# A change to a kernel

A Trainium2 kernel in raw Bass. Each change is traced through the code before it is run; then its result is given, and at the end why.

## The inputs

From the reference program:

~~~python
kernel_name = 'mk_gnn_ffn_d1_gnn_r32_7e50d7'
~~~

The reference program's inputs, by name, type and shape:

~~~text
x: float32 [3125, 256]
src: int32 [50000]
dst: int32 [50000]
L0_gnn_conv_weight: float32 [256, 256]
L0_gnn_conv_bias: float32 [256]
L0_gnn_self_weight: float32 [256, 256]
L0_gnn_bias: float32 [256]
L0_gnn_gamma: float32 [256]
L0_gnn_beta: float32 [256]
L0_ffn_gate_w: float32 [256, 8]
L0_ffn_gate_b: float32 [8]
L0_ffn_w1: float32 [8, 256, 1024]
L0_ffn_b1: float32 [8, 1024]
L0_ffn_w2: float32 [8, 1024, 256]
L0_ffn_b2: float32 [8, 256]
~~~

## The kernel

This version passes the check below. Parts that the changes do not touch are left out, as marked.

~~~python
from contextlib import ExitStack
from math import ceil
import concourse.bass as bass
from concourse import mybir
ALU = mybir.AluOpType
ACT = mybir.ActivationFunctionType
AX_X = mybir.AxisListType.X
F32 = mybir.dt.float32
F32R = mybir.dt.float32r
BF16 = mybir.dt.bfloat16
I32 = mybir.dt.int32
NT = 25
MARGIN = 4
BATCH = 8
DPG = 2
TB = 3
XG = 5
EPS = 1e-5
ROUND = 12582912.0
NOWHERE = 1.0e6
FLT_MAX = 3.4028234663852886e38
CAPACITY_FACTOR = 1.25
INFINITE = 1.0e4
LG = 4
T_BANKS = (5, 6, 7)
TURN = 3
E_BANKS = (4, 1)
L_BANKS = (2, 3)
def gnn_then_moe(nc, x, src, dst, conv_w, conv_b, self_w, self_b, gamma, beta,
                 gate_w, gate_b, w1, b1, w2, b2, out):
    N, D = x.shape
    E = src.shape[0]
    NX, _, F = w1.shape
    NP = N // NT
    NCH = E // NP
    CPT = NCH // NT
    WIN = CPT + 2 * MARGIN
    RING = 2 * CPT
    NB = WIN // BATCH
    KD = D // 128
    KF = F // 128
    CAP = max(1, ceil(CAPACITY_FACTOR * N / NX))
    SLOTS = 512
    SP4 = ceil(CAP / 4)
    SC = 4 * SP4
    TOK, PRB, RES = D, D + 1, D + 4
    ROW = RES + D
    GRP = 100
    NG = NCH // GRP
    HALVES = ((0, KD * F), (KD * F, KD * F + KF * D))
    BN_POOL = (1, 2, 3)
    ROUTES = ((0, 3 * LG), (3 * LG, NT))
    NQ = ceil(NT / LG)
    TX = NT // XG
    DC = NCH // (XG * DPG)
    NDEG = XG * DPG
    def owner(t):
        if t // TX == XG - 1:
            return "dve"
        return "pool" if t // TX >= 1 and t % TX >= 2 else "act"
    def h2_count(who, tiles):
        return sum(owner(t) == who for t in range(tiles))
    assert NT * NP == N and NCH * NP == E and CPT * NT == NCH and SC <= SLOTS
    assert WIN % BATCH == 0 and MARGIN * 2 == BATCH and NT % 2 == 1 and NX % 2 == 0
    table = nc.dram_tensor("message_table", (N, D), F32).ap()
    slots = nc.dram_tensor("dispatched_rows", (NX * SLOTS, ROW), F32).ap()
    with ExitStack() as ctx:
        def sb(name, shape, dt=F32):
            return ctx.enter_context(nc.sbuf_tensor(name, shape, dt))
        def sem(name):
            return ctx.enter_context(nc.semaphore(name))
        FB = 4
        part_a, part_b, part_c, part_d = 52 * 1024, NT * D * FB, RING * D * FB, 12 * 1024
        part_e = 2 * (KD * F + KF * D) * FB
        part_f = (KD * F + KF * D) * FB
        arena_at = ceil(nc.sbuf_base / 32) * 32
        sb("arena", [128, (part_a + part_b + part_c + part_d + part_e + part_f) // FB])
        class Part:
            def __init__(self, start, size):
                self.at, self.end = arena_at + start, arena_at + start + size
            def place(self, name, shape, dt=F32):
                size = 2 if dt == BF16 else 4
                for n in shape[1:]:
                    size *= n
                t = nc.alloc_sbuf_tensor_at(name, shape, dt, offset=self.at)
                self.at += ceil(size / 32) * 32
                assert self.at <= self.end, name
                return t
        starts = [0, part_a, part_a + part_b, part_a + part_b + part_c, part_a + part_b + part_c + part_d,
                  part_a + part_b + part_c + part_d + part_e]
        def part(n):
            return Part(starts[n], (part_a, part_b, part_c, part_d, part_e, part_f)[n])
        XY = part(0).place("XY", [NP, NT, ROW])
        Y = XY[:, :, 0:D]
        X = XY[:, :, RES:ROW]
        Z = part(1).place("Z", [NP, NT, D])
        G = part(2).place("G", [NP, RING, D])
        OH = part(3).place("OH", [NP, WIN, NP])
# ... lines 99 to 109 left out
        p = part(2)
        lgT = p.place("lgT", [NX, 2, LG * NP])
        t8a = p.place("t8a", [NP, NT, NX])
        t8b = p.place("t8b", [NP, NT, NX])
        raw = part(5).place("raw", [128, KD * F + KF * D])
        w_hi, w_lo = [], []
# ... lines 116 to 122 left out
        R = p.place("R", [SP4, 2, 4, D])
# ... lines 124 to 132 left out
        def w1_of(a):
            return a[:, 0:KD * F].rearrange("p (k f) -> p k f", k=KD)
        def w2_of(a):
            return a[:, KD * F:].rearrange("p (k d) -> p k d", k=KF)
        empty = sb("empty", [SP4, 1, ROW])
        ident = sb("ident", [128, 128])
# ... lines 139 to 163 left out
        std = sb("std", [NP, NT])
        rstd = sb("rstd", [NP, NT])
        nmr = sb("nmr", [NP, NT])
        rstd1 = sb("rstd1", [NP, NT])
        sqdeg = sb("sqdeg", [NT, NP])
# ... lines 169 to 175 left out
        bnr = sb("bnr", [NP, 4, D])
        lg = sb("lg", [NP, NT, NX])
        pick = sb("pick", [NP, NT, NX], BF16)
        v25 = sb("v25", [NP, 5, NT])
        slot_i = sb("slot_i", [NP, NT], I32)
        tok_i = sb("tok_i", [SP4, 2, 4], I32)
        PS = ctx.enter_context(nc.psum_tensor("PS", [128, 8, 512], F32))
# ... lines 183 to 215 left out
        out_init = sem("out_init")
        var2_ready, std2_ready, nmr_ready, h2_turned, h2T_ready = (
            sem(s) for s in ("var2_ready", "std2_ready", "nmr_ready", "h2_turned", "h2T_ready"))
        h2_ready = {who: sem(f"h2_ready_{who}") for who in ("act", "pool", "dve")}
        logits_done, logits_copied, logits_turned = (
            sem(s) for s in ("logits_done", "logits_copied", "logits_turned"))
        shifted, exped, picked, counted, slots_ready, probs_ready, scattered = (
            sem(s) for s in ("shifted", "exped", "picked", "counted", "slots_ready", "probs_ready", "scattered"))
        raw_ld = [sem(f"raw_ld{half}") for half in range(2)]
        w_hi_ready, w_lo_ready = sem("w_hi_ready"), sem("w_lo_ready")
# ... lines 226 to 232 left out
        NCONST = 10
        block = ctx.enter_context(nc.Block())
        def one(n):
            return bass.ds(n, 1)
        def hold(eng, s, n):
            eng.wait_ge(s, n)
            eng.sem_inc(passed, 1)
        def past(n):
            return n + 1
        def free(g, k):
            return TX * g + max(0, k - 1)
        @block.sync
        def _(sp):
            def edge_list(a):
                return a.rearrange("(k p j) -> p k j", k=NG, j=NP)
            sp.dma_start(erow[:, 0], edge_list(dst)).then_inc(dst_ld, 16)
            xt = x.rearrange("(t p) d -> p t d", p=NP)
# ... lines 250 to 253 left out
            def weights(e, first=False):
                sources = (w1[one(e)].rearrange("a (k p) f -> p (a k) f", p=128),
                           w2[one(e)].rearrange("a (k p) d -> p (a k) d", p=128))
                for half, (place, source) in enumerate(zip((w1_of(raw), w2_of(raw)), sources)):
                    if not first:
                        sp.wait_ge(w_hi_ready, 2 * e - 1 + half)
                        sp.wait_ge(w_lo_ready, 2 * e - 1 + half)
                    sp.dma_start(place, source).then_inc(raw_ld[half], 16)
            def load_rows(e, b):
                sp.dma_start(R[:, b], slots[bass.ds(e * SLOTS, SC), 0:D]
                             .rearrange("(p j) c -> p j c", j=4)).then_inc(r_ld[b], 16)
            def load_tail(e, b):
                sp.dma_start(tail[:, b], slots[bass.ds(e * SLOTS, SC), D:ROW]
                             .rearrange("(p j) c -> p j c", j=4)).then_inc(tail_ld[b], 16)
            weights(0, True)
            sp.wait_ge(consts, NCONST)
            for e in range(NX):
                sp.dma_start(slots[e * SLOTS:e * SLOTS + SC, :].rearrange("(p j) c -> p j c", j=4),
                             empty[:].to_broadcast([SP4, 4, ROW])).then_inc(empties_stored, 16)
            tt = table.rearrange("(t p) d -> p t d", p=NP)
            for g in range(XG):
# ... lines 275 to 287 left out
            sp.wait_ge(out_init, 16 * XG)
            sp.dma_start(b2row[:], b2.rearrange("(a e) d -> a e d", a=1).to_broadcast([SP4, NX, D])).then_inc(b2_ld, 16)
            def inputs(e, b):
                sp.wait_ge(r_turned, e - 1)
                load_rows(e, b)
                weights(e)
            def tokens(e, i, b):
                sp.wait_ge(y_ready, e - 1)
                load_tail(e, b)
                sp.wait_ge(placed[b], 64 * i)
                sp.sem_inc(yb_free, 1)
# ... lines 299 to 310 left out
        def _(pool):
# ... lines 312 to 344 left out
            pool.tensor_tensor(Y[:, a:z, :], Y[:, a:z, :],
                               dinv[:, a:z].unsqueeze(2).to_broadcast([NP, TX, D]), ALU.mult).then_inc(y_scaled[4], 1)
            pool.wait_ge(table_stored, 16 * XG)
            def gather_half(half, i):
# ... lines 349 to 385 left out
            for n, g in enumerate(BN_POOL):
                piece = Z[:, g * TX:(g + 1) * TX, :]
                pool.tensor_tensor(piece, piece, bnr[:, 2].unsqueeze(1).to_broadcast([NP, TX, D]),
                                   ALU.mult).then_inc(pool_step, 1)
                pool.wait_ge(pool_step, 4 + n)
                pool.tensor_tensor(piece, piece, bnr[:, 3].unsqueeze(1).to_broadcast([NP, TX, D]),
                                   ALU.add).then_inc(bn_part, 1)
            for t in range(NT):
                if owner(t) == "pool":
                    pool.wait_ge(nmr_ready, 2 + t // TX + 1)
                    pool.tensor_scalar(Y[:, t, :], X[:, t, :], rstd[:, t:t + 1], nmr[:, t:t + 1],
                                       ALU.mult, ALU.add).then_inc(h2_ready["pool"], 1)
            for n, (t0, t1) in enumerate(ROUTES):
                pool.wait_ge(slots_ready, n + 1)
                pool.wait_ge(probs_ready, n + 1)
                for who in h2_ready:
                    if h2_count(who, t1) > 0:
                        pool.wait_ge(h2_ready[who], h2_count(who, t1))
                for t in range(t0, t1):
                    if t == 0:
                        pool.wait_ge(empties_stored, 16 * NX)
                    pool.indirect_dma_start(
                        out=slots, out_offset=bass.IndirectOffsetOnAxis(ap=slot_i[:, t:t + 1], axis=0),
                        in_=XY[:, t, :], in_offset=None,
                        bounds_check=NX * SLOTS - 1, oob_is_err=False).then_inc(scattered, 16)
            pool.wait_ge(scattered, 16 * NT)
            pool.wait_ge(out_init, 16 * XG)
            def low_parts(e, b):
                for half, (a, z) in enumerate(HALVES):
                    hold(pool, w_hi_ready, 2 * e + half + 1)
                    pool.tensor_tensor(w_lo[b][:, a:z], raw[:, a:z], w_hi[b][:, a:z].bitcast(F32),
                                       ALU.subtract).then_inc(w_lo_ready, 1)
            def place_rows(e, b):
                hold(pool, y_ready, e + 1)
                for j in range(4):
                    pool.indirect_dma_start(
                        out=out, out_offset=bass.IndirectOffsetOnAxis(ap=tok_i[:, b, j:j + 1], axis=0),
                        in_=yb[:, b, j, :], in_offset=None,
                        bounds_check=N - 1, oob_is_err=False).then_inc(placed[b], 16)
# ... lines 425 to 432 left out
        def _(act):
# ... lines 434 to 436 left out
            for c, v in enumerate((conv_b, self_b, gamma, beta)):
                act.dma_start(rows[:, c], v.rearrange("(a d) -> a d", a=1).to_broadcast([NP, D])).then_inc(rows_ld, 16)
            act.dma_start(wg[:], gate_w.rearrange("(k p) e -> p k e", p=128)).then_inc(gate_ld, 16)
            act.dma_start(gb[:], gate_b.rearrange("(e a) -> e a", a=1)).then_inc(gate_ld, 16)
# ... lines 441 to 448 left out
            def copy_hT(g, k):
                act.wait_ge(h_turned, past(TX * g + k + 1))
                act.wait_ge(xw_done, past(free(g, k)))
                act.activation(hT[:, k % 2], PS[:, 3 + k % 2, 0:KD * NP].rearrange("p (k n) -> p k n", k=KD),
                               ACT.Copy).then_inc(hT_ready, 1)
            def copy_xw(g, k):
                act.wait_ge(xw_done, past(TX * g + k + 1))
                act.activation(Y[:, one(TX * g + k), :].rearrange("p a d -> p (a d)"), PS[0:NP, 5 + k % 2, 0:D],
                               ACT.Copy).then_inc(xw_copied, 1)
# ... lines 458 to 463 left out
            def layernorm(g, first, k):
                act.wait_ge(h_turned, past(TX * (g - 1) + k + 1))
                t = one(first + k)
                act.activation(h5[:, k], X[:, t, :].rearrange("p a d -> p (a d)"), ACT.Identity, bias=nmr[:, t],
                               scale=rstd[:, t]).then_inc(h_ready, 1)
            act.wait_ge(nmr_ready, 1)
            for k in range(TX):
                layernorm(XG, 0, k)
# ... lines 472 to 481 left out
            def stage(i, half, first=False):
                if not first:
                    for s in range(half * CPT, (half + 1) * CPT):
                        act.wait_ge(gathered[s], 16 * i)
                act.activation(idx[:, half * CPT:(half + 1) * CPT],
                               srcT[:, bass.ds(RING * i + half * CPT, CPT)], ACT.Copy).then_inc(idx_staged, 1)
            stage(0, 0, True)
            stage(0, 1, True)
            def copy_self(g, first, k):
                act.wait_ge(xw_done, past(TX * g + k + 1))
                act.activation(Z[:, one(first + k), :].rearrange("p a d -> p (a d)"), PS[0:NP, 5 + k % 2, 0:D],
                               ACT.Copy).then_inc(xw_copied, 1)
            def second_lap(g, first, last=False):
                for k in range(TX):
                    copy_hT(g, k)
                    if k >= 1:
                        copy_self(g, first, k - 1)
                    if not last:
                        layernorm(g + 1, first + TX, k)
                copy_self(g, first, TX - 1)
            with act.Fori(XG, 2 * XG - 1) as g:
                second_lap(g, TX * (g - XG))
            second_lap(2 * XG - 1, NT - TX, last=True)
            def high_parts(e, b):
                for half, (a, z) in enumerate(HALVES):
                    act.wait_ge(raw_ld[half], 16 * (e + 1))
                    act.activation(w_hi[b][:, a:z], raw[:, a:z], ACT.Copy).then_inc(w_hi_ready, 1)
            def square(t, b, done):
                act.wait_ge(dev_ready, t + 1)
                act.activation(dev[:, b, 1], dev[:, b, 0], ACT.Square).then_inc(done, 1)
            def two_squares(i):
                stage(i, 0)
                square(2 * i - 2, 0, squared)
                stage(i, 1)
                square(2 * i - 1, 1, squared)
            two_squares(1)
            act.wait_ge(missed, 1)
            high_parts(0, 0)
            with act.Fori(2, NT // 2) as i:
                two_squares(i)
            stage(NT // 2, 0)
            square(NT - 3, 0, squared)
            square(NT - 2, 1, squared)
            square(NT - 1, 0, squared)
            act.wait_ge(flag_ready, 1)
            late = act.value_load(flag[0:1, 0:1], min_val=0, max_val=E)
            with act.If(late > 0):
                with act.Fori(0, NT) as t:
                    act.wait_ge(fx_dev, t + 1)
                    act.activation(dev[:, 0, 1], dev[:, 0, 0], ACT.Square).then_inc(fx_squared, 1)
            act.wait_ge(bn_scale, 1)
            act.activation(bnr[:, 1], bnr[:, 0], ACT.Sqrt, bias=eps[0:NP, 0:1]).then_inc(bnstd, 1)
            act.wait_ge(gate_ld, 32)
            def copy_h2T(t):
                act.wait_ge(h2_turned, t + 1)
                if t >= TB:
                    act.wait_ge(logits_done, t - TB + 1)
                act.activation(hT[:, t % TB], PS[:, T_BANKS[t % TB], 0:KD * NP].rearrange("p (k n) -> p k n", k=KD),
                               ACT.Copy).then_inc(h2T_ready, 1)
            def copy_logits(q):
                n = min(LG, NT - LG * q)
                act.wait_ge(logits_done, LG * q + n)
                if q >= 2:
                    act.wait_ge(logits_turned, q - 1)
                act.activation(lgT[:, q % 2, 0:n * NP], PS[0:NX, E_BANKS[q % 2], 0:n * NP], ACT.Identity,
                               bias=gb[:]).then_inc(logits_copied, 1)
            def copy_tile(t):
                copy_h2T(t)
                if t % LG == AFTER - 1 and t >= LG:
                    copy_logits(t // LG - 1)
            AFTER = 2
            for g in range(XG):
                act.wait_ge(var2_ready, g + 1)
                act.activation(std[:, g * TX:(g + 1) * TX], mv[:, g * TX:(g + 1) * TX, 1], ACT.Sqrt,
                               bias=eps[0:NP, 0:1]).then_inc(std2_ready, 1)
                if g >= 1:
                    for t in range((g - 1) * TX, g * TX):
                        copy_tile(t)
                if g < XG - 1:
                    act.wait_ge(nmr_ready, 2 + g + 1)
                for t in range(g * TX, (g + 1) * TX):
                    if owner(t) == "act":
                        act.activation(Y[:, t, :], X[:, t, :], ACT.Identity, bias=nmr[:, t:t + 1],
                                       scale=rstd[:, t:t + 1]).then_inc(h2_ready["act"], 1)
            def exp_part(n):
                t0, t1 = ROUTES[n]
                act.wait_ge(shifted, n + 1)
                act.activation(t8b[:, t0:t1], t8a[:, t0:t1], ACT.Exp).then_inc(exped, 1)
            for t in range((XG - 1) * TX, NT):
                copy_tile(t)
                if t == NT - 1 - TURN:
                    exp_part(0)
            for q in range(NQ - 2, NQ):
                copy_logits(q)
            exp_part(1)
            act.wait_ge(b1_ready, 1)
            def high_rows(e):
                act.wait_ge(r_turned, e + 1)
                act.activation(buf_hi[:], PS[:, 0:KD, 0:SC], ACT.Copy).then_inc(buf_hi_ready, 1)
            def hidden(e):
                for f in range(KF):
                    act.wait_ge(hid_done, KF * e + f + 1)
                    act.wait_ge(hid_lo_ready, past(KF * e + f - 1) if f >= 2 else past(KF * e))
                    act.activation(hid[:, f % 2], PS[:, 2 + f % 2, 0:SC], ACT.Relu,
                                   bias=b1c[:, one(KF * e + f)]).then_inc(hid_relu, 1)
                    act.wait_ge(hid_relu, KF * e + f + 1)
                    act.wait_ge(ffn_done, past(e))
                    act.activation(hid_hi[:, f], hid[:, f % 2], ACT.Copy).then_inc(hid_hi_ready, 1)
            high_rows(0)
            act.wait_ge(scattered, 16 * NT)
            act.wait_ge(out_init, 16 * XG)
            hidden(0)
            high_parts(1, 1)
            high_rows(1)
            with act.Fori(1, NX // 2) as i:
                for b in range(2):
                    hidden(2 * i - 1 + b)
                    high_rows(2 * i + b)
                    high_parts(2 * i + b, b)
            hidden(NX - 1)
        @block.tensor
        def _(pe):
            for s in (h_turned, xw_done, ffn_done):
                pe.sem_inc(s, 1)
            pe.sem_inc(deg_counted, DPG)
            pe.wait_ge(ident_ready, 1)
            idn = ident[0:NP, 0:NP]
            def turn_edges(which):
                pe.wait_ge(erow_conv, which + 1)
                for k in range(NG):
                    mm = pe.transpose(PS[0:NP, which, k * GRP:(k + 1) * GRP], erow_f[:, which, k],
                                      ident[0:GRP, 0:GRP])
                mm.then_inc(erow_turned, 1)
            turn_edges(0)
            def turn_h(g, k):
                pe.wait_ge(h_ready, TX * g + k + 1)
                pe.wait_ge(hT_ready, past(free(g, k)))
                for c in range(KD):
                    mm = pe.transpose(PS[:, 3 + k % 2, c * NP:(c + 1) * NP], h5[:, k, c * 128:(c + 1) * 128], idn)
                mm.then_inc(h_turned, 1)
            def times_w(g, k, which):
                pe.wait_ge(hT_ready, past(TX * g + k + 1))
                pe.wait_ge(xw_copied, past(free(g, k)))
                for c in range(KD):
                    mm = pe.matmul(PS[0:NP, 5 + k % 2, 0:D], hT[:, k % 2, c], wcs[:, c, which * D:(which + 1) * D],
                                   start=(c == 0), stop=(c == KD - 1))
                mm.then_inc(xw_done, 1)
            def count(g, b):
                pe.wait_ge(onehot_deg, DPG * g + b + 1)
                for k in range(DC):
                    mm = pe.matmul(PS[0:NT, 2, 0:NP], onq[:, b, :, k], onr[:, b, :, k],
                                   start=False, stop=False, skip_group_check=True)
                mm.then_inc(deg_counted, 1)
# ... lines 635 to 672 left out
            def sum_dev(t, b, ready, stop=False):
                pe.wait_ge(ready, t + 1)
                for c in range(2):
                    mm = pe.matmul(PS[0:NP, 2 + c, 0:D], ones[:], dev[:, b, c], start=False, stop=stop,
                                   skip_group_check=True)
                return mm
            def zero_sums():
                for c in range(2):
                    pe.matmul(PS[0:NP, 2 + c, 0:D], nought[:], rows[:, 0], start=True, stop=False,
                              skip_group_check=True)
# ... lines 683 to 688 left out
            def two_tiles(i):
                aggregate(2 * i, 0, -MARGIN, 0, WIN, i)
                sum_dev(2 * i - 2, 0, squared).then_inc(dev_summed, 1)
                aggregate(2 * i + 1, 1, half, 0, WIN, i)
                sum_dev(2 * i - 1, 1, squared).then_inc(dev_summed, 1)
            two_tiles(1)
            pe.wait_ge(missed, 1)
            pe.matmul(PS[0:1, 7, 0:1], ones[:, 0:1], missing[:], start=True, stop=True).then_inc(missed_sum, 1)
            with pe.Fori(2, NT // 2) as i:
                two_tiles(i)
            aggregate(NT - 1, 0, -MARGIN, 0, CPT + MARGIN, NT // 2)
            sum_dev(NT - 3, 0, squared).then_inc(dev_summed, 1)
            sum_dev(NT - 2, 1, squared).then_inc(dev_summed, 1)
            sum_dev(NT - 1, 0, squared, stop=True).then_inc(dev_summed, 1)
            pe.wait_ge(flag_ready, 1)
            late = pe.value_load(flag[0:1, 0:1], min_val=0, max_val=E)
            with pe.If(late > 0):
                with pe.Fori(0, NCH) as c:
                    with pe.Fori(0, NT) as t:
                        pe.wait_ge(fx_gathered, 16 * (c + 1))
                        pe.wait_ge(fx_onehot, NT * c + t + 1)
                        pe.matmul(PS[0:NP, 4, 0:D], OH[:, 0], G[:, 0, :], start=True, stop=True).then_inc(fx_mm, 1)
                zero_sums()
                with pe.Fori(0, NT) as t:
                    sum_dev(t, 0, fx_squared).then_inc(fx_summed, 1)
            pe.wait_ge(gate_ld, 32)
            def turn_h2(t):
                pe.wait_ge(h2_ready[owner(t)], h2_count(owner(t), t + 1))
                if t >= TB:
                    pe.wait_ge(h2T_ready, t - TB + 1)
                for k in range(KD):
                    mm = pe.transpose(PS[:, T_BANKS[t % TB], k * NP:(k + 1) * NP], Y[:, t, k * 128:(k + 1) * 128], idn)
                mm.then_inc(h2_turned, 1)
            def logits(t):
                q, n = t // LG, t % LG
                pe.wait_ge(h2T_ready, t + 1)
                if n == 0 and q >= 2:
                    pe.wait_ge(logits_copied, q - 1)
                for k in range(KD):
                    mm = pe.matmul(PS[0:NX, E_BANKS[q % 2], n * NP:(n + 1) * NP], wg[:, k], hT[:, t % TB, k],
                                   start=(k == 0), stop=(k == KD - 1))
                mm.then_inc(logits_done, 1)
            def turn_logits(q):
                pe.wait_ge(logits_copied, q + 1)
                for t in range(LG * q, min(NT, LG * (q + 1))):
                    mm = pe.transpose(PS[0:NP, L_BANKS[t >= ROUTES[1][0]], t * NX:(t + 1) * NX],
                                      lgT[:, q % 2, (t % LG) * NP:(t % LG + 1) * NP], ident[0:NX, 0:NX])
                mm.then_inc(logits_turned, 1)
            def count_tokens(n):
                t0, t1 = ROUTES[n]
                pe.wait_ge(picked, n + 1)
                counts = PS[0:NP, 0, 0:NT * NX].rearrange("p (t e) -> p t e", e=NX)
                pe.matmul(counts[:, t0:t1], upper[:], pick[:, t0:t1], start=True, stop=False, skip_group_check=True)
                for t in range(t1 - 1):
                    a = max(t + 1, t0)
                    mm = pe.matmul(counts[:, a:t1], ones_bf[:], pick[:, t].unsqueeze(1).to_broadcast([NP, t1 - a, NX]),
                                   start=False, stop=(t == t1 - 2), skip_group_check=True)
                mm.then_inc(counted, 1)
            for t in range(NT):
                turn_h2(t)
                if t >= TB - 1:
                    done = t - TB + 1
                    logits(done)
                    if done % LG == 2 and done >= LG:
                        turn_logits(done // LG - 1)
                if t == NT - 1 - TURN:
                    count_tokens(0)
            for t in range(NT - TB + 1, NT):
                logits(t)
            for q in range(NQ - 2, NQ):
                turn_logits(q)
            count_tokens(1)
            def turn_rows(e, i, b):
                pe.wait_ge(r_ld[b], 16 * (i + 1))
                for j in range(4):
                    for k in range(KD):
                        mm = pe.transpose(PS[:, k, j * SP4:(j + 1) * SP4], R[:, b, j, k * 128:(k + 1) * 128],
                                          ident[0:SP4, 0:SP4])
                mm.then_inc(r_turned, 1)
            def hidden(e, b):
                pe.wait_ge(buf_hi_ready, e + 1)
                pe.wait_ge(buf_lo_ready, e + 1)
                pe.wait_ge(w_hi_ready, 2 * e + 1)
                pe.wait_ge(w_lo_ready, 2 * e + 1)
                h, l = w1_of(w_hi[b]), w1_of(w_lo[b])
                for f in range(KF):
                    cols = slice(f * 128, (f + 1) * 128)
                    if f >= 2:
                        pe.wait_ge(hid_relu, KF * e + f - 1)
                    for k in range(KD):
                        pe.matmul(PS[:, 2 + f % 2, 0:SC], h[:, k, cols], buf_hi[:, k], start=(k == 0), stop=False)
                        pe.matmul(PS[:, 2 + f % 2, 0:SC], h[:, k, cols], buf_lo[:, k], start=False, stop=False)
                        mm = pe.matmul(PS[:, 2 + f % 2, 0:SC], l[:, k, cols], buf_hi[:, k],
                                       start=False, stop=(k == KD - 1))
                    mm.then_inc(hid_done, 1)
            def results(e, b):
                pe.wait_ge(w_hi_ready, 2 * e + 2)
                pe.wait_ge(w_lo_ready, 2 * e + 2)
                pe.wait_ge(y_copied, past(4 * e))
                h, l = w2_of(w_hi[b]), w2_of(w_lo[b])
                for f in range(KF):
                    pe.wait_ge(hid_lo_ready, past(KF * e + f + 1))
                    for j in range(4):
                        cols = slice(j * SP4, (j + 1) * SP4)
                        o = PS[0:SP4, 4 + j, 0:D]
                        pe.matmul(o, hid_hi[:, f, cols], h[:, f], start=(f == 0), stop=False)
                        pe.matmul(o, hid_hi[:, f, cols], l[:, f], start=False, stop=False)
                        mm = pe.matmul(o, hid_lo[:, f, cols], h[:, f], start=False, stop=(f == KF - 1))
                mm.then_inc(ffn_done, 1)
            turn_rows(0, 0, 0)
            hidden(0, 0)
            turn_rows(1, 0, 1)
            results(0, 0)
            with pe.Fori(1, NX // 2) as i:
                hidden(2 * i - 1, 1)
                turn_rows(2 * i, i, 0)
                results(2 * i - 1, 1)
                hidden(2 * i, 0)
                turn_rows(2 * i + 1, i, 1)
                results(2 * i, 0)
            hidden(NX - 1, 1)
            results(NX - 1, 1)
        @block.vector
        def _(dve):
            done = [0]
            def link(ins):
                done[0] += 1
                ins.then_inc(dve_step, 1)
                dve.wait_ge(dve_step, done[0])
            def flat(a):
                return a.rearrange("p a d -> p (a d)")
            for s in (y_copied, hid_lo_ready):
                dve.sem_inc(s, 1)
# ... lines 822 to 824 left out
            def layer_stats(g, ready):
                for t in range(g * TX, (g + 1) * TX):
                    ins = dve.bn_stats(stats[:, t], X[:, t, :])
                link(ins)
                for t in range(g * TX, (g + 1) * TX):
                    ins = dve.bn_aggr(mv[:, t], stats[:, t])
                ins.then_inc(ready, 1)
            def layer_rstd(g, root):
                dve.wait_ge(root, g + 1)
                return dve.reciprocal(rstd[:, g * TX:(g + 1) * TX], std[:, g * TX:(g + 1) * TX])
            for g in range(XG):
                dve.wait_ge(x_ld[g], 16)
                layer_stats(g, var_ready)
                if g == 0:
                    dve.wait_ge(erow_turned, 1)
                    link(dve.tensor_copy(dstT[:], PS[0:NP, 0, 0:NCH]))
                    link(dve.tensor_scalar(qf[:], dstT[:], 1.0 / NP, 0.5 / NP - 0.5, ALU.mult, ALU.add))
                    link(dve.tensor_scalar(rf[:], qf[:], ROUND, None, ALU.add))
                    link(dve.tensor_scalar(qf[:], rf[:], ROUND, None, ALU.subtract))
                    dve.tensor_copy(q_bf[:], qf[:])
                    link(dve.scalar_tensor_tensor(out=r_bf[:], in0=qf[:], scalar=-float(NP), in1=dstT[:],
                                                  op0=ALU.mult, op1=ALU.add))
                if g == 1:
                    dve.wait_ge(src_ld, 16)
# ... lines 849 to 853 left out
            dve.wait_ge(rstd_ready, NT)
            dve.scalar_tensor_tensor(out=nmr[:], in0=mv[:, :, 0], scalar=-1.0, in1=rstd[:], op0=ALU.mult,
                                     op1=ALU.mult).then_inc(nmr_ready, 1)
            dve.tensor_scalar(rstd1[:], rstd[:], 1.0, None, ALU.add).then_inc(nmr_ready, 1)
            def layernorm(g, first):
                dve.wait_ge(h_turned, past(TX * g))
                for k in range(TX):
                    dve.tensor_scalar(h5[:, k], flat(X[:, one(first + k), :]), mv[:, one(first + k), 0],
                                      rstd[:, one(first + k)], ALU.subtract, ALU.mult).then_inc(h_ready, 1)
            with dve.Fori(0, XG) as g:
                layernorm(g, TX * g)
                for b in range(DPG):
                    dve.wait_ge(deg_counted, DPG * g + b + 1)
                    c = bass.ds(DC * (DPG * g + b), DC)
                    dve.tensor_tensor(onq[:, b], q_bf[:, c].unsqueeze(1).to_broadcast([NP, NT, DC]), lanes[:, 0:NT],
                                      ALU.is_equal)
                    dve.tensor_tensor(onr[:, b], r_bf[:, c].unsqueeze(1).to_broadcast([NP, NP, DC]), lanes[:],
                                      ALU.is_equal).then_inc(onehot_deg, 1)
            dve.wait_ge(degsqrt_turned, 1)
            dve.reciprocal(dinv[:], PS[0:NP, 0, 0:NT]).then_inc(dinv_ready, 1)
            dve.wait_ge(dinv_ready, 1)
            dve.wait_ge(xw_copied, past(NT))
            for g in range(2):
                a, z = g * TX, (g + 1) * TX
                dve.tensor_tensor(Y[:, a:z, :], Y[:, a:z, :], dinv[:, a:z].unsqueeze(2).to_broadcast([NP, TX, D]),
                                  ALU.mult).then_inc(y_scaled[g], 1)
            def onehot_tile(t, par, skip, end, first=False):
                n = end - skip
                dve.tensor_scalar(dloc[:, par, skip:end], dstT[:, bass.ds(CPT * t - MARGIN + skip, n)],
                                  tile0[:, one(t)], None, ALU.subtract).then_inc(dloc_ready, 1)
                dve.wait_ge(dloc_ready, t + 1)
                for b in range(NB):
                    if not first:
                        dve.wait_ge(batch_done, NB * (t - 1) + b + 1)
                    for k in range(max(skip, b * BATCH), min(end, (b + 1) * BATCH)):
                        ins = dve.tensor_scalar(OH[:, k], lane[:], dloc[:, par, k:k + 1], None, ALU.is_equal)
                    ins.then_inc(onehots, 1)
            onehot_tile(0, 0, MARGIN, WIN, first=True)
            dve.wait_ge(nmr_ready, 2)
            dve.wait_ge(rows_ld, 64)
            link(dve.tensor_tensor(bnr[:, 0], rows[:, 0], rows[:, 1], ALU.add))
            with dve.Fori(XG, 2 * XG) as g:
                first = TX * (g - XG)
                dve.wait_ge(h_ready, TX * (g + 1))
                for k in range(TX):
                    t = one(first + k)
                    ins = dve.tensor_scalar(flat(X[:, t, :]), flat(X[:, t, :]), rstd1[:, t], nmr[:, t],
                                            ALU.mult, ALU.add)
                ins.then_inc(xh_ready, 1)
                dve.wait_ge(xw_copied, past(TX * (g + 1)))
                piece = Z[:, bass.ds(first, TX), :]
                dve.tensor_tensor(piece, piece, bnr[:, 0].unsqueeze(1).to_broadcast([NP, TX, D]), ALU.add) \
                   .then_inc(z_biased, 1)
            for g in range(XG):
                dve.wait_ge(y_scaled[g], TX if g in (2, 3) else 1)
            dve.wait_ge(z_biased, XG)
            def own_messages(t):
                dve.scalar_tensor_tensor(out=flat(Z[:, one(t), :]), in0=flat(Y[:, one(t), :]), scalar=dinv[:, one(t)],
                                         in1=flat(Z[:, one(t), :]), op0=ALU.mult, op1=ALU.add).then_inc(own_added, 1)
            def finish_tile(t, par):
                dve.wait_ge(own_added, t + 1)
                dve.wait_ge(batch_done, NB * (t + 1))
                dve.scalar_tensor_tensor(out=flat(Z[:, one(t), :]), in0=PS[0:NP, par, 0:D], scalar=dinv[:, one(t)],
                                         in1=flat(Z[:, one(t), :]), op0=ALU.mult, op1=ALU.add).then_inc(z_done, 1)
            def deviate(t, b, first=False):
                if not first:
                    dve.wait_ge(dev_summed, t - 1)
                dve.tensor_tensor(dev[:, b, 0], flat(Z[:, one(t), :]), shift[:], ALU.subtract).then_inc(dev_ready, 1)
            dve.memset(nought[:], 0.0)
            link(dve.memset(XY[:, :, D:RES], 0.0))
            link(dve.tensor_copy(XY[:, :, TOK], tokid[:]))
            own_messages(0)
            onehot_tile(1, 1, 0, WIN)
# ... lines 927 to 940 left out
            link(dve.tensor_tensor(qf[:], dstT[:], hi[:], ALU.is_ge))
            link(dve.tensor_tensor(rf[:], rf[:], qf[:], ALU.add))
            dve.reduce_sum(missing[:], rf[:], axis=AX_X).then_inc(missed, 1)
            link(dve.scalar_tensor_tensor(out=qf[:], in0=dstT[:], scalar=1.0, in1=rf[:], op0=ALU.add, op1=ALU.mult))
            link(dve.tensor_scalar(qf[:], qf[:], -1.0, None, ALU.add))
            dve.wait_ge(missed_sum, 1)
            dve.tensor_copy(flag[:], PS[0:1, 7, 0:1]).then_inc(flag_ready, 1)
# ... lines 948 to 964 left out
            deviate(NT - 2, 1)
            finish_tile(NT - 1, 0)
            dve.wait_ge(z_done, NT)
            deviate(NT - 1, 0)
            late = dve.value_load(flag[0:1, 0:1], min_val=0, max_val=E)
            with dve.If(late > 0):
                with dve.Fori(0, NCH) as c:
                    dve.tensor_scalar(fx_loc[:], tile0[:], -1.0, qf[:, one(c)], ALU.mult, ALU.add) \
                       .then_inc(fx_located, 1)
                    dve.tensor_copy(fx_idx[:], srcT[:, one(c)]).then_inc(fx_staged, 1)
                    with dve.Fori(0, NT) as t:
                        dve.wait_ge(fx_located, c + 1)
                        dve.tensor_scalar(OH[:, 0], lane[:], fx_loc[:, one(t)], None, ALU.is_equal) \
                           .then_inc(fx_onehot, 1)
                        dve.wait_ge(fx_mm, NT * c + t + 1)
                        dve.scalar_tensor_tensor(out=flat(Z[:, one(t), :]), in0=PS[0:NP, 4, 0:D],
                                                 scalar=dinv[:, one(t)], in1=flat(Z[:, one(t), :]),
                                                 op0=ALU.mult, op1=ALU.add).then_inc(fx_added, 1)
                        dve.wait_ge(fx_added, NT * c + t + 1)
                dve.wait_ge(dev_summed, NT)
                with dve.Fori(0, NT) as t:
                    dve.tensor_tensor(dev[:, 0, 0], flat(Z[:, one(t), :]), shift[:], ALU.subtract).then_inc(fx_dev, 1)
                    hold(dve, fx_summed, t + 1)
            dve.wait_ge(dev_summed, NT)
            link(dve.tensor_scalar(bnr[:, 3], PS[0:NP, 2, 0:D], 1.0 / N, None, ALU.mult))
            dve.tensor_tensor(shift[:], shift[:], bnr[:, 3], ALU.add)
            link(dve.tensor_tensor(bnr[:, 2], bnr[:, 3], bnr[:, 3], ALU.mult))
            dve.scalar_tensor_tensor(out=bnr[:, 0], in0=PS[0:NP, 3, 0:D], scalar=1.0 / N, in1=bnr[:, 2],
                                     op0=ALU.mult, op1=ALU.subtract).then_inc(bn_scale, 1)
            dve.wait_ge(bnstd, 1)
            link(dve.reciprocal(bnr[:, 2], bnr[:, 1]))
            link(dve.tensor_tensor(bnr[:, 2], bnr[:, 2], rows[:, 2], ALU.mult))
            link(dve.tensor_tensor(bnr[:, 3], shift[:], bnr[:, 2], ALU.mult))
            dve.tensor_tensor(bnr[:, 3], rows[:, 3], bnr[:, 3], ALU.subtract).then_inc(bn_rows, 1)
            dve.wait_ge(bn_rows, 1)
            def layer_norms(g):
                link(layer_rstd(g, std2_ready))
                a, z = g * TX, (g + 1) * TX
                dve.scalar_tensor_tensor(out=nmr[:, a:z], in0=mv[:, a:z, 0], scalar=-1.0, in1=rstd[:, a:z],
                                         op0=ALU.mult, op1=ALU.mult).then_inc(nmr_ready, 1)
            def scale_and_shift(g):
                piece = Z[:, g * TX:(g + 1) * TX, :]
                link(dve.tensor_tensor(piece, piece, bnr[:, 2].unsqueeze(1).to_broadcast([NP, TX, D]), ALU.mult))
                link(dve.tensor_tensor(piece, piece, bnr[:, 3].unsqueeze(1).to_broadcast([NP, TX, D]), ALU.add))
            scale_and_shift(0)
            for g in range(XG):
                a, z = g * TX, (g + 1) * TX
                if g in BN_POOL:
                    dve.wait_ge(bn_part, g - BN_POOL[0] + 1)
                dve.scalar_tensor_tensor(out=X[:, a:z, :], in0=Z[:, a:z, :], scalar=0.0, in1=X[:, a:z, :],
                                         op0=ALU.max, op1=ALU.add).then_inc(x2_ready, 1)
                dve.wait_ge(x2_ready, g + 1)
                layer_stats(g, var2_ready)
                if g >= 1:
                    layer_norms(g - 1)
                if g == 1:
                    scale_and_shift(XG - 1)
            layer_norms(XG - 1)
            dve.wait_ge(nmr_ready, 2 + XG)
            for t in range(NT):
                if owner(t) == "dve":
                    dve.tensor_scalar(Y[:, t, :], X[:, t, :], rstd[:, t:t + 1], nmr[:, t:t + 1],
                                      ALU.mult, ALU.add).then_inc(h2_ready["dve"], 1)
            counts = PS[0:NP, 0, 0:NT * NX].rearrange("p (t e) -> p t e", e=NX)
            def route(n):
                t0, t1 = ROUTES[n]
                nt = t1 - t0
                best, total, chosen, place, lost = (v25[:, c, t0:t1] for c in range(5))
                def wide(a):
                    return a.unsqueeze(2).to_broadcast([NP, nt, NX])
                logit = PS[0:NP, L_BANKS[n], 0:NT * NX].rearrange("p (t e) -> p t e", e=NX)[:, t0:t1]
                work, picks = lg[:, t0:t1], pick[:, t0:t1]
                dve.wait_ge(logits_turned, ceil(t1 / LG))
                link(dve.tensor_reduce(best, logit, AX_X, ALU.max))
                dve.tensor_tensor(t8a[:, t0:t1], logit, wide(best), ALU.subtract).then_inc(shifted, 1)
                link(dve.tensor_tensor(work, logit, wide(best), ALU.is_equal))
                link(dve.tensor_tensor(work, work, rank[:, t0:t1], ALU.mult))
                link(dve.tensor_reduce(chosen, work, AX_X, ALU.max))
                dve.tensor_tensor(picks, work, wide(chosen), ALU.is_equal).then_inc(picked, 1)
                dve.wait_ge(picked, n + 1)
                dve.wait_ge(counted, n + 1)
                link(dve.tensor_tensor(work, counts[:, t0:t1], picks, ALU.mult))
                link(dve.tensor_reduce(place, work, AX_X, ALU.add))
                dve.tensor_scalar(lost, place, float(CAP), NOWHERE, ALU.is_gt, ALU.mult)
                link(dve.scalar_tensor_tensor(out=place, in0=chosen, scalar=-float(SLOTS), in1=place,
                                              op0=ALU.mult, op1=ALU.add))
                dve.scalar_tensor_tensor(out=slot_i[:, t0:t1], in0=place, scalar=float(NX * SLOTS - 1), in1=lost,
                                         op0=ALU.add, op1=ALU.add).then_inc(slots_ready, 1)
            def probabilities(n):
                t0, t1 = ROUTES[n]
                dve.wait_ge(exped, n + 1)
                link(dve.tensor_reduce(v25[:, 1, t0:t1], t8b[:, t0:t1], AX_X, ALU.add))
                dve.reciprocal(XY[:, t0:t1, PRB], v25[:, 1, t0:t1]).then_inc(probs_ready, 1)
            for n in range(len(ROUTES)):
                route(n)
                probabilities(n)
            def low_rows(e):
                dve.wait_ge(buf_hi_ready, e + 1)
                dve.tensor_tensor(buf_lo[:], PS[:, 0:KD, 0:SC], buf_hi[:].bitcast(F32),
                                  ALU.subtract).then_inc(buf_lo_ready, 1)
            def low_hidden(e):
                for f in range(KF):
                    dve.wait_ge(hid_hi_ready, KF * e + f + 1)
                    dve.tensor_tensor(hid_lo[:, f], hid[:, f % 2], hid_hi[:, f].bitcast(F32),
                                      ALU.subtract).then_inc(hid_lo_ready, 1)
            base, LINKS = done[0], 7
            def take_results(e, b):
                dve.wait_ge(ffn_done, past(e + 1))
                dve.wait_ge(yb_free, e + 1)
                for j in range(4):
                    dve.tensor_tensor(yb[:, b, j], PS[0:SP4, 4 + j, 0:D], flat(b2row[:, one(e), :]),
                                      ALU.add).then_inc(y_copied, 1)
            def finish(e, i, b):
                n = 0
                def then(ins):
                    nonlocal n
                    n += 1
                    ins.then_inc(dve_step, 1)
                    hold(dve, dve_step, LINKS * e + (base + n))
                hold(dve, tail_ld[b], 16 * (i + 1))
                dve.tensor_copy(tok_i[:, b], tail[:, b, :, TOK - D])
                dve.wait_ge(y_copied, past(4 * e + 4))
                for j in range(4):
                    ins = dve.tensor_scalar(yb[:, b, j], yb[:, b, j], tail[:, b, j, PRB - D:PRB - D + 1], None,
                                            ALU.mult)
                then(ins)
                y = yb[:, b].rearrange("p j d -> p (j d)")
                then(dve.tensor_scalar(fin_a[:], y, FLT_MAX, None, ALU.is_le))
                then(dve.scalar_tensor_tensor(out=fin_b[:], in0=y, scalar=-FLT_MAX, in1=fin_a[:],
                                              op0=ALU.is_ge, op1=ALU.subtract))
                then(dve.tensor_scalar(fin_b[:], fin_b[:], INFINITE, None, ALU.mult))
                then(dve.scalar_tensor_tensor(out=fin_a[:].bitcast(I32), in0=y, scalar=-FLT_MAX, in1=fin_a[:],
                                              op0=ALU.is_ge, op1=ALU.mult))
                then(dve.copy_predicated(fin_b[:], fin_a[:].bitcast(I32), y))
                then(dve.tensor_tensor(yb[:, b], fin_b[:].rearrange("p (j d) -> p j d", j=4),
                                       tail[:, b, :, RES - D:ROW - D], ALU.add))
                dve.sem_inc(y_ready, 1)
                assert n == LINKS
            low_rows(0)
            low_hidden(0)
            low_rows(1)
            dve.wait_ge(b2_ld, 16)
            with dve.Fori(1, NX // 2) as i:
                take_results(2 * i - 2, 0)
                low_hidden(2 * i - 1)
                low_rows(2 * i)
                finish(2 * i - 2, i - 1, 0)
                take_results(2 * i - 1, 1)
                low_hidden(2 * i)
                low_rows(2 * i + 1)
                finish(2 * i - 1, i - 1, 1)
            take_results(NX - 2, 0)
            low_hidden(NX - 1)
# ... lines 1118 to 1120 left out
INPUTS = ["x", "src", "dst", "L0_gnn_conv_weight", "L0_gnn_conv_bias", "L0_gnn_self_weight", "L0_gnn_bias",
          "L0_gnn_gamma", "L0_gnn_beta", "L0_ffn_gate_w", "L0_ffn_gate_b", "L0_ffn_w1", "L0_ffn_b1",
          "L0_ffn_w2", "L0_ffn_b2"]
def kernel(**inputs):
# ... lines 1125 to 1129 left out
    for name in INPUTS:
        a = np.ascontiguousarray(inputs[name])
        arrays[f"in_{name}"] = a
        args.append(nc.dram_tensor(f"in_{name}", a.shape, mybir.dt.from_np(a.dtype), kind="ExternalInput").ap())
    shape = arrays["in_x"].shape
    args.append(nc.dram_tensor("out", shape, F32, kind="ExternalOutput").ap())
    gnn_then_moe(nc, *args)
    r = run_bass_kernel_spmd(nc, [arrays], core_ids=[0])
    return r.results[0]["out"]
~~~

## The check

Each version is built for the chip and then run in the instruction-level simulator with its race detector on. The run must end, and the outputs must be finite and agree with the reference within bounds. A version can fail by a data race, a semaphore race, a deadlock, NaN or inf, wrong values, a read of memory that it has not written, or a refusal by the build. The simulator fills memory that was never written with NaN and refuses most reads of bytes that still belong to an earlier tile.

## Change 1, to the kernel above

~~~diff
--- before.py
+++ after.py
@@ -23,7 +23,7 @@
 INFINITE = 1.0e4
 LG = 4
 T_BANKS = (5, 6, 7)
-TURN = 3
+TURN = 4
 E_BANKS = (4, 1)
 L_BANKS = (2, 3)
 def gnn_then_moe(nc, x, src, dst, conv_w, conv_b, self_w, self_b, gamma, beta,
@@ -549,7 +549,7 @@
                 copy_h2T(t)
                 if t % LG == AFTER - 1 and t >= LG:
                     copy_logits(t // LG - 1)
-            AFTER = 2
+            AFTER = 1
             for g in range(XG):
                 act.wait_ge(var2_ready, g + 1)
                 act.activation(std[:, g * TX:(g + 1) * TX], mv[:, g * TX:(g + 1) * TX, 1], ACT.Sqrt,
@@ -749,7 +749,7 @@
                 if t >= TB - 1:
                     done = t - TB + 1
                     logits(done)
-                    if done % LG == 2 and done >= LG:
+                    if done % LG == 0 and done >= LG:
                         turn_logits(done // LG - 1)
                 if t == NT - 1 - TURN:
                     count_tokens(0)
@@ -1019,19 +1019,12 @@
                     layer_norms(g - 1)
                 if g == 1:
                     scale_and_shift(XG - 1)
-            layer_norms(XG - 1)
-            dve.wait_ge(nmr_ready, 2 + XG)
-            for t in range(NT):
-                if owner(t) == "dve":
-                    dve.tensor_scalar(Y[:, t, :], X[:, t, :], rstd[:, t:t + 1], nmr[:, t:t + 1],
-                                      ALU.mult, ALU.add).then_inc(h2_ready["dve"], 1)
             counts = PS[0:NP, 0, 0:NT * NX].rearrange("p (t e) -> p t e", e=NX)
-            def route(n):
+            def choose(n):
                 t0, t1 = ROUTES[n]
-                nt = t1 - t0
-                best, total, chosen, place, lost = (v25[:, c, t0:t1] for c in range(5))
+                best, chosen = v25[:, 0, t0:t1], v25[:, 1, t0:t1]
                 def wide(a):
-                    return a.unsqueeze(2).to_broadcast([NP, nt, NX])
+                    return a.unsqueeze(2).to_broadcast([NP, t1 - t0, NX])
                 logit = PS[0:NP, L_BANKS[n], 0:NT * NX].rearrange("p (t e) -> p t e", e=NX)[:, t0:t1]
                 work, picks = lg[:, t0:t1], pick[:, t0:t1]
                 dve.wait_ge(logits_turned, ceil(t1 / LG))
@@ -1041,6 +1034,10 @@
                 link(dve.tensor_tensor(work, work, rank[:, t0:t1], ALU.mult))
                 link(dve.tensor_reduce(chosen, work, AX_X, ALU.max))
                 dve.tensor_tensor(picks, work, wide(chosen), ALU.is_equal).then_inc(picked, 1)
+            def place(n):
+                t0, t1 = ROUTES[n]
+                chosen, place, lost = (v25[:, c, t0:t1] for c in range(1, 4))
+                work, picks = lg[:, t0:t1], pick[:, t0:t1]
                 dve.wait_ge(picked, n + 1)
                 dve.wait_ge(counted, n + 1)
                 link(dve.tensor_tensor(work, counts[:, t0:t1], picks, ALU.mult))
@@ -1053,11 +1050,20 @@
             def probabilities(n):
                 t0, t1 = ROUTES[n]
                 dve.wait_ge(exped, n + 1)
-                link(dve.tensor_reduce(v25[:, 1, t0:t1], t8b[:, t0:t1], AX_X, ALU.add))
-                dve.reciprocal(XY[:, t0:t1, PRB], v25[:, 1, t0:t1]).then_inc(probs_ready, 1)
-            for n in range(len(ROUTES)):
-                route(n)
-                probabilities(n)
+                link(dve.tensor_reduce(v25[:, 4, t0:t1], t8b[:, t0:t1], AX_X, ALU.add))
+                dve.reciprocal(XY[:, t0:t1, PRB], v25[:, 4, t0:t1]).then_inc(probs_ready, 1)
+            choose(0)
+            layer_norms(XG - 1)
+            dve.wait_ge(nmr_ready, 2 + XG)
+            for t in range(NT):
+                if owner(t) == "dve":
+                    dve.tensor_scalar(Y[:, t, :], X[:, t, :], rstd[:, t:t + 1], nmr[:, t:t + 1],
+                                      ALU.mult, ALU.add).then_inc(h2_ready["dve"], 1)
+            place(0)
+            probabilities(0)
+            choose(1)
+            place(1)
+            probabilities(1)
             def low_rows(e):
                 dve.wait_ge(buf_hi_ready, e + 1)
                 dve.tensor_tensor(buf_lo[:], PS[:, 0:KD, 0:SC], buf_hi[:].bitcast(F32),
~~~

### Trace

1. The hunks in diff order.
 - `TURN` 3 to 4: places `exp_part(0)` on act and `count_tokens(0)` on pe at tile 20.
 - `AFTER` 2 to 1: moves `copy_logits` in `copy_tile` from t % 4 == 1 to t % 4 == 0 (`lgT`, banks 4 and 1, `logits_copied`).
 - `done % LG == 2` to `== 0`: moves `turn_logits` (banks 2 and 3, `logits_turned`).
 - `layer_norms(XG - 1)` and the dve h2 tiles leave their place before the routing.
 - `route` splits into `choose` and `place`; `v25` rows become best 0, chosen 1, place 2, lost 3.
 - `probabilities` uses `v25` row 4. The new order is `choose(0)`, `layer_norms(4)`, dve tiles 20 to 24, `place(0)`, `probabilities(0)`, then the same for part 1.

2. `TURN`. NT - 1 - 4 = 20. Act's last loop is `range((XG - 1) * TX, NT)` = 20..24, so `exp_part(0)` is still issued exactly once. It waits for `shifted` 1, from `choose(0)`. Pe's `count_tokens(0)` comes after `turn_h2(20)`, which needs one `h2_ready["dve"]`. On dve that increment follows `choose(0)`, so `picked` 1 is also issued by then. That hunk is consistent in itself.

3. `AFTER`: which calls does act make? `if t % LG == AFTER - 1 and t >= LG: copy_logits(t // LG - 1)` now fires at t = 4, 8, 12, 16, 20, 24 with q = 0, 1, 2, 3, 4, 5. Before, it fired at t = 5, 9, 13, 17, 21 with q = 0..4. The name is read when `copy_tile` is called, after its assignment, so the definition order is harmless.

4. First trip on act. At g = 0 act waits for `var2_ready` 1, takes the root, waits for `nmr_ready` 3, and writes h2 for tiles 0 to 4 (all owner "act"). At g = 1 it takes the root, then runs `for t in range((g - 1) * TX, g * TX): copy_tile(t)`, tiles 0..4. Only after that come `nmr_ready` 4 and the act-owned tiles of group 1. From `owner`, 5 // 5 = 1 and 5 % 5 = 0, so tiles 5 and 6 are act's and 7, 8, 9 are pool's.

5. At t = 4 in that loop act runs `copy_h2T(4)`, then `copy_logits(0)`: `act.wait_ge(logits_done, LG * q + n)` with q = 0, n = 4, a wait for 4. Can pe reach `logits(3)`? Pe's loop has `turn_h2(t)` first, then `done = t - TB + 1; logits(done)`. With TB = 3, `logits(3)` belongs to t = 5. So `turn_h2(5)` precedes it in pe's program.

6. `turn_h2(5)` waits `pe.wait_ge(h2_ready[owner(t)], h2_count(owner(t), t + 1))`, which is `h2_ready["act"]` >= 6 (tiles 0..5). At that moment act has issued five such increments. The sixth is the activation of tile 5, placed on act after the `copy_tile` loop it is blocked in. The increments to `logits_done` come only from `mm.then_inc(logits_done, 1)`, one per `logits`, and stand at 3 after pe's t = 4. The opening increments on pe cover `h_turned`, `xw_done`, `ffn_done` and `deg_counted`, not this one.

7. The cycle is therefore: act at `copy_logits(0)` needs `logits_done` 4; pe at `turn_h2(5)` needs `h2_ready["act"]` 6; act would give that later in its own stream. An engine's waits are met in its stream order, and the Trainium skill's debugging text calls an unsatisfiable set of semaphore waits a usual source of a hang. With the old `AFTER` the call fell at t = 5, in the g = 2 loop, after tile 5 had been normalised, so pe could pass. No timing breaks the new cycle.

8. Do the later calls close by themselves? t = 8 (g = 2) needs `logits(7)`, behind `turn_h2(9)`, a pool tile needing `nmr_ready` 4, given by dve's `layer_norms(1)`. t = 12 (g = 3) needs `turn_h2(13)`, a pool tile needing `nmr_ready` 5. t = 16 (g = 4) needs `turn_h2(17)`, pool, `nmr_ready` 6 from `layer_norms(3)`. These would be satisfiable; only the first trip crosses a group edge into an act tile.

9. Last trip: t = 24 calls `copy_logits(5)`, and `for q in range(NQ - 2, NQ)` with NQ = ceil(25 / 4) = 7 calls q = 5 again. `logits_copied` would reach 7 with the duplicate, before q = 6 is copied. Then `turn_logits(6)`, which waits for 7, could read `lgT[:, 0]` too early. This is a second fault: a data race on `lgT` and the wrong slice for tile 24. It lies behind the cycle of step 7.

10. `turn_logits`. On pe `done % 4 == 0` with done >= 4 gives done = 4, 8, 12, 16, 20 and q = 0..4, followed by 5 and 6 after the loop: each once. `choose(0)` needs `logits_turned` ceil(12 / 4) = 3, issued at done = 12, t = 14. Tile 14 is pool's group 2, whose `nmr` dve issues before `choose(0)`. The early `choose(0)` thus does not wait on dve tiles by itself.

11. Banks: `choose(0)` reads bank 2, tiles 0..11, all written by the third turn; tiles 12 onwards go to bank 3 through `L_BANKS[t >= ROUTES[1][0]]`. Logits use banks 4 and 1, transposes 5 to 7, and counts bank 0. So dve's read shares no bank with pe's writes of that time.

12. `v25` rows: `choose` writes 0 and 1, `place` unpacks `range(1, 4)` as chosen 1, place 2, lost 3, and `probabilities` uses 4. The local name `place` inside function `place` shadows nothing used there. `chosen` is ordered for `place` by `link` and the `picked` wait.

13. The moved `layer_norms(4)` needs `std2_ready` 5, which act issues at the top of g = 4, before its tile copies. The wait `nmr_ready` 2 + XG = 7 still precedes the dve tiles.

14. Weighing: the act and pe cycle at tile 4 against tile 5 is certain on every schedule, and it is met before any duplicated copy. Up to that point the streams of act, pe and dve are those of the passing kernel. The forecast is a hang, with act stuck at `logits_done` 4 and pe at `h2_ready["act"]` 6, and dve then stopping at `std2_ready` 3 in `layer_norms(2)`.

Verdict before the run: it deadlocks (chance of passing: 2 in 100).

### Result

The version deadlocked.

~~~text
DeadlockException: Deadlock detected!
simulate(): machine quiescent with 27 timeline(s) still parked — deadlock:
  core 0 I-127: parked on SemWait { wait: SyncWait { sync_type: semaphore, id: 205, ant_name: Some("x2_ready"), wait_mode: sem_ge_imm, wait_value: Some(5), wait_reg: None }, receive_overhead_ns: 0 }
  core 0 I-1329: parked on SemWait { wait: SyncWait { sync_type: semaphore, id: 215, ant_name: Some("logits_done"), wait_mode: sem_ge_imm, wait_value: Some(4), wait_reg: None }, receive_overhead_ns: 8 }
  core 0 I-2494: parked on SemWait { wait: SyncWait { sync_type: semaphore, id: 212, ant_name: Some("h2_ready_act"), wait_mode: sem_ge_imm, wait_value: Some(6), wait_reg: None }, receive_overhead_ns: 12 }
  core 0 I-4383: parked on SemWait { wait: SyncWait { sync_type: semaphore, id: 208, ant_name: Some("std2_ready"), wait_mode: sem_ge_imm, wait_value: Some(3), wait_reg: None }, receive_overhead_ns: 7 }
[cut]
~~~

## Trying a fix

Steps 5 to 7 found it: `logits_done` 4 is act's wait, `h2_ready_act` 6 is pe's, `std2_ready` 3 is dve's. The message is cut. `AFTER = 1` set it off; copying one tile later also removes step 9's duplicate.

~~~diff
--- before.py
+++ after.py
@@ -550,5 +550,5 @@
                 if t % LG == AFTER - 1 and t >= LG:
                     copy_logits(t // LG - 1)
-            AFTER = 1
+            AFTER = 2
             for g in range(XG):
                 act.wait_ge(var2_ready, g + 1)
~~~

Copies fall at t = 5, 9, 13, 17, 21 with q = 0 to 4; the tail does 5 and 6 once each. Tile 5 is normalised before its copy, so pe passes. The earlier turns at done = 4 to 20 find their copies issued one tile before, without needing pe to go further. `choose(0)` needs three turns, the last at t = 14, before group 4. The remaining risk is the unexercised routing order or left-out lines; it looks small. Chance of passing: 91 in 100.

The patched version passed the check.

The run confirms that restoring `AFTER = 2` cures the hang under the check; it was not run on a chip. It adds no wait. It gives up the one-tile-earlier `copy_logits` calls, a hunk of the change, and keeps `TURN = 4`, which calls `exp_part(0)` and `count_tokens(0)` one tile earlier, the earlier `turn_logits` and the split routing. These passed together, so no hunk is proven alone.

## Why change 1 failed

The deciding rule is from the code: each stream meets its waits in order, so a wait must not need an increment that its own engine issues later. Before the change, `AFTER = 2` put the first copy in the g = 2 pass, after act had issued tiles 5 and 6. A chip would hang too (not run there); the Trainium skill's page on debugging hangs names unsatisfiable semaphore waits as a usual cause.

The trace in hindsight. The forecast of a hang was right. Steps 5 and 6 decided it, and the message bears out the three waits forecast in step 14. It does not name the owner of the `x2_ready` wait.

Step 9's second fault stands by the code: t = 24 adds a second `copy_logits(5)`, eight copies in all, so the seventh increment comes before q = 6 is copied. No run reached it, as it lay behind the hang. The patched version lacks it: the calls in `copy_tile` give q = 0 to 4, and the tail gives 5 and 6. Its pass fits the closures of steps 10 to 13.

To carry over. When a change moves a consumer's wait earlier in its engine's stream, trace what the producer must pass before that increment, and check that none of it is issued later by the waiting engine, above all at group edges. Recount the calls at the last iteration against the loop tail.
